# A change to a kernel

A Trainium2 kernel in raw Bass. Each change is traced through the code before it is run; then its result is given, and at the end why.

## The inputs

The reference program's inputs, by name, type and shape:

~~~text
x: float32 [4, 750, 128]
L0_tok_Wl: float32 [124, 128]
L0_tok_bl: float32 [124]
L0_tok_bias: float32 [128]
L0_tok_Wc: float32 [512, 128, 31]
L0_tok_bc: float32 [512]
L0_tok_W2: float32 [128, 512]
L0_tok_b2: float32 [128]
L0_attn_W_qkv: float32 [128, 192]
L0_attn_W_out: float32 [64, 128]
L0_attn_b_out: float32 [128]
L0_ffn_Wa: float32 [3, 160, 160]
L0_ffn_ba: float32 [3, 160]
L0_ffn_Ws: float32 [3, 160, 160]
L0_ffn_bs: float32 [3, 160]
L1_attn_k: float32 [8, 128, 60, 60]
L1_attn_v: float32 [8, 128, 60, 60]
L1_attn_w_qkvs: float32 [128, 128]
L1_attn_fc_w: float32 [128, 128]
L1_attn_fc_b: float32 [128]
L1_attn_gamma: float32 [128]
L1_attn_beta: float32 [128]
L1_ffn_router_w: float32 [64, 128]
L1_ffn_bias: float32 [64]
L1_ffn_shared_w_gate: float32 [2, 64, 128]
L1_ffn_shared_w_up: float32 [2, 64, 128]
L1_ffn_shared_w_down: float32 [2, 128, 64]
L1_ffn_w_gate: float32 [64, 64, 128]
L1_ffn_w_up: float32 [64, 64, 128]
L1_ffn_w_down: float32 [64, 128, 64]
~~~

## The kernel

This version passes the check below. Parts that the changes do not touch are left out, as marked.

~~~python
from contextlib import ExitStack, contextmanager
import numpy as np
import concourse.bass as bass
from concourse import mybir
F32 = mybir.dt.float32
F16 = mybir.dt.float16
ALU = mybir.AluOpType
ACT = mybir.ActivationFunctionType
AX = mybir.AxisListType.X
B, T_IN, C = 4, 750, 128
HEADS, TAPS = 4, 31
HID = 512
MC = HID // 128
T = T_IN - TAPS + 1
P = 120
R = T // P
HALF = T // 2
LEFT = (TAPS - 1) // 2
WT = 94
WIN = WT + TAPS - 1
NW = 8
GW = 4
TP = NW * WT
KEYS = 7200
KW = 128
KT = KEYS // KW
TAIL = KEYS - KT * KW
CH = 4 * KW
NCH = KEYS // CH
TILES = KT + 1
CHUNKS = NCH + 1
MAXIMA = NCH * R + 1
E, FF, TOPK = 64, 64, 6
CAP = int(B * T * TOPK * 2.0 / E)
PAIRS = E // 2
NSEQ = PAIRS + 1
MT = 480
NMC = B * T // MT
# ... lines 39 to 42 left out
X_SCALE = 16.0
# ... lines 44 to 63 left out
def layer_order(b):
    steps = side_steps(b)
    slots = 3 * MC * 4
    for i in range(slots):
        first, last = 2, slots
# ... lines 69 to 74 left out
        for kind, at, what, k in steps:
# ... lines 76 to 82 left out
PAIR_S = {x: n + 1 for n, x in enumerate([("transpose", 0), ("value", 0)] + [("score", r) for r in range(R)]
                                         + [("transpose", 1)])}
# ... lines 85 to 90 stand in the diff
    def link(self, ins):
        ins.then_inc(self.sem, 1)
# ... lines 93 to 105 stand in the diff
    def take(self, *shape, dtype=F32):
        n = int(np.prod(shape))
        words = n if dtype == F32 else (n + 1) // 2
        assert self.at + words <= self.words, (self.at + words, self.words)
        piece = self.tensor[:, self.at:self.at + words]
        self.at += words
        if dtype != F32:
            piece = piece.bitcast(dtype)[:, 0:n]
        if len(shape) == 2:
            piece = piece.rearrange("p (a b) -> p a b", a=shape[0])
        if len(shape) == 3:
            piece = piece.rearrange("p (a b c) -> p a b c", a=shape[0], b=shape[1])
        return piece
def tower(nc, d, out, stop_after=9):
    ctx = ExitStack()
    with ctx:
        def sb(name, shape, dt=F32):
            return ctx.enter_context(nc.sbuf_tensor(name, shape, dt))
        def sem(name):
            return ctx.enter_context(nc.semaphore(name))
        ps = ctx.enter_context(nc.psum_tensor("ps", [128, 8, 512], F32))
        h = sb("h", [P, B * R, C])
        xres = sb("xres", [P, B * R, C])
        gates = sb("gates", [128, B * T], F16)
        ident = sb("ident", [128, 128])
        ones = sb("ones", [128, 128])
        ones16 = sb("ones16", [128, 128], F16)
        causal = sb("causal", [P, P])
        before = sb("before", [P, P], F16)
# ... lines 135 to 137 left out
        rows = sb("rows", [P, 6, C])
        rw_sb = sb("rw_sb", [128, E])
        rb_sb = sb("rb_sb", [1, E])
        g0 = sb("g0", [128, 128])
        m0 = sb("m0", [128, 128])
        g1 = sb("g1", [128, 128])
        m1 = sb("m1", [128, 128])
        zrow = sb("zrow", [1, 512], F16)
        carry = sb("carry", [P, E])
        stats = sb("stats", [P, R, 6])
        mv = sb("mv", [P, R, 2])
        rstd = sb("rstd", [P, R])
# ... lines 150 to 152 left out
        idle = sb("idle", [P, 1])
# ... lines 154 to 156 left out
        den = sb("den", [P, R])
        rden = sb("rden", [P, R])
# ... lines 159 to 170 left out
        region_k.at = 0
# ... lines 172 to 175 left out
        q_hi = region_b.take(B, T, dtype=F16)
        q_lo = region_b.take(B, T, dtype=F16)
# ... lines 178 to 184 left out
        region_c = Region(sb("region_c", [128, 8060]), 8060)
# ... lines 186 to 188 left out
        wo_sb = region_c.take(128)[0:64]
        w1_sb = region_c.take(128)
# ... lines 191 to 197 stand in the diff
        prT = region_c.take(T)[0:P]
        at_c = region_c.at
        region_c.at = 0
        wc_f = [region_c.take(WPIECE) for _ in range(2)]
        region_c.at = 0
        p_hi = [region_c.take(T, dtype=F16) for _ in range(2)]
        p_lo = [region_c.take(T, dtype=F16) for _ in range(2)]
        region_c.at = at_c
# ... lines 206 to 224 left out
        region_c.at = at_c
# ... lines 226 to 228 left out
        vf_tail = region_c.take(TAIL)
        shift = [region_c.take(R, P, dtype=F16)[0:P] for _ in range(2)]
# ... lines 231 to 267 stand in the diff
        s = {n: sem(n) for n in names}
        s_wc = [sem(f"wc_in{u}") for u in range(2)]
# ... lines 270 to 274 left out
        def bank(n, parts=128):
            return ps[0:parts, n]
        def two(n, parts=128):
            return ps[0:parts, n:n + 2, 0:HALF]
        def halves(ap):
            return ap.rearrange("p (a b) -> p a b", a=2)
        def stage_end(eng, n):
            eng.drain()
            eng.sem_inc(s["stage"], 1)
            eng.wait_ge(s["stage"], 5 * n)
# ... lines 285 to 288 left out
        def taps_of(n):
            odd = 8 - n % 2
            piece = wc_f[n % 2][:, 0:(8 + odd) * 128].rearrange("p (t c) -> p t c", c=128)
# ... lines 292 to 297 stand in the diff
            (wq_sb, "WqT"), (wk_sb, "WkT"), (wv_sb, "WvT"), (wo_sb, "Wo"),
            (w1_sb, "W1"), (fc_sb, "fcT"), (bc_sb, "bc"), (w2_sb, "W2T"), (causal, "causal"),
            (before, "before"), (rw_sb, "rwT"), (rb_sb, "rb"),
# ... lines 301 to 306 left out
        def _(sp):
            sp.dma_start(xt, d["xT"][0]).then_inc(s["x_in"], 16)
            for dst, name in mix_loads:
                sp.dma_start(dst[:], d[name]).then_inc(s["mix_in"], 16)
            for dst, name in const_loads:
                sp.dma_start(dst[:], d[name]).then_inc(s["const_in"], 16)
            for n, name in enumerate(row_loads):
                sp.dma_start(rows[:, n, :], d[name].partition_broadcast(P)).then_inc(s["const_in"], 16)
# ... lines 315 to 360 left out
        def _(pool):
# ... lines 362 to 377 left out
            for n in range(2 * MC):
                m, half = divmod(n, 2)
# ... lines 380 to 392 left out
            def power_of_variance(n):
                pool.wait_ge(s["var_ready"], n)
                own.link(g.tensor_tensor(vare[:], mv[:, :, 1], eps[:], ALU.add))
                g.tensor_tensor(rstd[:], vare[:], power[:], ALU.pow).then_inc(s["rstd_ready"], 1)
# ... lines 397 to 399 left out
            for b in range(B):
# ... lines 401 to 410 left out
                def split(c2, u):
                    at = bass.ds(c2 * (2 * CH) + u * CH, CH)
                    pool.wait_ge(s_kf[u], 16 * ((NCH // 2) * b + c2 + 1))
                    pool.wait_ge(s["ones_ready"], 1)
                    own.link(g.tensor_copy(kh[:, at], kf[u]))
                    g.tensor_tensor(kl[:, at], kf[u], kh[:, at], ALU.subtract).then_inc(s["klo_ready"], 1)
                if b == 0:
                    for c in range(NCH):
                        for k, (what, r) in enumerate(ATTN_STEPS):
                            if what == "norm" and k // 2 == c - 1:
# ... lines 421 to 429 stand in the diff
                hi, lo = ((wg_hi, wg_lo), (wu_hi, wu_lo), (wd_hi, wd_lo))[n // NWP]
                pool.wait_ge(s_wf[n % 2], 16 * (n // 2 + 1))
                own.link(g.tensor_scalar(wf[n % 2], wf[n % 2], X_SCALE, None, ALU.mult))
# ... lines 433 to 441 stand in the diff
            def low_part(n, u):
                pool.wait_ge(s["a_hi_ready"], n + 1)
                g.tensor_tensor(a_lo[u], ac[u], a_hi[u], ALU.subtract).then_inc(s["a_lo_ready"], 1)
# ... lines 445 to 450 left out
        def _(act):
# ... lines 452 to 457 left out
            def mix(b, what, k):
# ... lines 459 to 465 left out
                elif what == "band":
                    act.wait_ge(s["shared_full"], SHARED[MIX, b, what, k])
                    a.activation(bandT, bank(SB, WIN)[:, 0:HEADS * WT], ACT.Copy).then_inc(s["shared_free"], 1)
                elif what == "split":
# ... lines 470 to 473 left out
                    a.activation(ys[b % 2][2][0], xsum, ACT.Copy).then_inc(s["y_hi_done"], 1)
            def attn(b, what, k):
                bk = attn_banks(b)
                if (what, k) in PAIR_S and what != "value":
                    if what == "score":
# ... lines 479 to 482 left out
                        if k >= 3:
                            last = a.activation(pr[:, HALF:(k + 1) * P], bank(bk + 1, P)[:, 0:(k - 2) * P],
# ... lines 485 to 491 stand in the diff
                    a.activation(halves(qg), two(bk + 2), ACT.Copy).then_inc(s["t_free"], 1)
                elif (what, k) == ("query", 1):
                    act.wait_ge(s["t_full"], NT * b + PAIR_T[what, k])
                    a.activation(halves(q_hi[:, b, :]), two(bk + 2), ACT.Copy).then_inc(s["q_hi_done"], 1)
# ... lines 496 to 501 left out
            def weights(n):
                m, half = divmod(n, 2)
# ... lines 504 to 532 left out
            def exponentials(b, t, u, parts=KW):
# ... lines 534 to 539 left out
                a.activation(halves(p_hi[u][0:parts]), st, ACT.Exp).then_inc(s["p_hi_ready"], 1)
                a.activation(st, st, ACT.Exp).then_inc(s["exp_sum"], 1)
            def values_high(b, c, parts=KW):
                n = CHUNKS * b + 1 + c
                act.wait_ge(s["vps_ready"], 2 + n + 1)
                if isinstance(c, int) and c < 0:
                    a.activation(v_hi[b % 2][0:TAIL, KT, 0:C], bank(5, TAIL)[:, 0:C], ACT.Copy
                                 ).then_inc(s["vh_ready"], 1)
                else:
# ... lines 549 to 554 stand in the diff
                    attn(B - 1, what, k)
                values_high(0, c)
            for b in range(B):
                exponentials(b, 0, 0)
# ... lines 559 to 585 stand in the diff
            def silu(n, u):
                act.wait_ge(s["gate_ps"], n + 1)
                act.wait_ge(s["up_free"], n + 1)
                a.activation(sg[u], bank(3 * u)[:, 0:MT], ACT.Silu, scale=1 / X_SCALE).then_inc(s["silu_done"], 1)
            def high_part(n, u):
                act.wait_ge(s["a_ready"], n + 1)
                act.wait_ge(s["down_done"], n + 1)
                a.activation(a_hi[u], ac[u], ACT.Copy).then_inc(s["a_hi_ready"], 1)
# ... lines 594 to 606 left out
        def _(dve):
# ... lines 608 to 645 left out
            def weights(n):
                m, half = divmod(n, 2)
# ... lines 648 to 666 left out
            def product_done(b, m, p):
                dve.wait_ge(s["prod_full"], 3 * (MC * b + m) + p + 1)
                if p == 0:
                    own.link(v.tensor_scalar(even_sb, bank(0)[:, 0:HALF + 1], 1 / W_SCALE, None, ALU.mult))
                    dve.sem_inc(s["prod_free"], 1)
                elif p == 1:
# ... lines 673 to 676 left out
                    dve.sem_inc(s["prod_free"], 1)
                    selu(b, m, 0, z_even)
                else:
                    own.link(v.scalar_tensor_tensor(out=z_odd, in0=bank(2)[:, 0:HALF], scalar=1 / W_SCALE,
                                                    in1=z_odd, op0=ALU.mult, op1=ALU.add))
                    dve.sem_inc(s["prod_free"], 1)
                    selu(b, m, 1, z_odd)
            def down(b, k):
                dve.wait_ge(s["shared_full"], SHARED[DOWN, b, "h", k])
                own.link(v.tensor_tensor(h[:, b * R + 3 * k:b * R + 3 * k + 3, :],
# ... lines 687 to 693 stand in the diff
                v.memset(idle[:], 0.0)
                for r in range(R):
# ... lines 696 to 706 stand in the diff
                if (what, k) == ("norm", 0):
                    layer_norm(xn, x, 3 * b + 1)
                    dve.sem_inc(s["xn_ready"], 1)
# ... lines 710 to 714 left out
                elif what == "score":
# ... lines 716 to 723 left out
                    dve.sem_inc(s["nmax_ready"], 1)
# ... lines 725 to 738 left out
                    dve.sem_inc(s["xn_ready"], 1)
# ... lines 740 to 766 left out
            def maximum_of(b, c, r):
                dve.wait_ge(s["mx_ps"], MAXIMA * b + 1 + R * c + r + 1)
                bk = 7 if b == 0 and r % 2 == 0 else 4
                v.tensor_reduce(mxk[:, r, bass.ds(c + 1, 1)], bank(bk, P), AX, ALU.max).then_inc(s["mx_free"], 1)
            def values_low(b, c):
                dve.wait_ge(s["vh_ready"], CHUNKS * b + 1 + c + 1)
                v.tensor_tensor(v_lo[b % 2][:, bass.ds(c * 4, 4), 0:C], bank(5).rearrange("p (t c) -> p t c", c=C),
                                v_hi[b % 2][:, bass.ds(c * 4, 4), 0:C], ALU.subtract).then_inc(s["vl_ready"], 1)
# ... lines 775 to 779 left out
            def prepare_tail(b):
                dve.wait_ge(s["vh_ready"], CHUNKS * b + 1)
                v.tensor_tensor(v_lo[b % 2][0:TAIL, KT, 0:C], bank(5, TAIL)[:, 0:C], v_hi[b % 2][0:TAIL, KT, 0:C],
                                ALU.subtract).then_inc(s["vl_ready"], 1)
                dve.wait_ge(s["mx_ps"], MAXIMA * b + 1)
                v.tensor_reduce(mxk[:, :, 0], bank(4, P)[:, 0:R * TAIL].rearrange("p (r k) -> p r k", r=R),
                                AX, ALU.max).then_inc(s["mx_free"], 1)
            def shifts(b):
                dve.wait_ge(s["mx_free"], 1 + MAXIMA * (b + 1))
                own.link(v.tensor_reduce(nm[:], mxk, AX, ALU.max, negate=True))
# ... lines 790 to 795 stand in the diff
                    maximum_of(0, c, r)
# ... lines 797 to 801 left out
            shifts(0)
# ... lines 803 to 816 stand in the diff
                    last = v.reciprocal(rden[:, r:r + 1], ps[0:P, 6 + r // 3, o + C:o + C + 1])
                own.link(last)
                for r in range(R):
                    o = (r % 3) * (C + 1)
                    x = xres[:, b * R + r, :]
                    last = v.scalar_tensor_tensor(out=x, in0=ps[0:P, 6 + r // 3, o:o + C],
# ... lines 823 to 883 stand in the diff
            def product(n, u, m):
# ... lines 885 to 890 left out
                dve.wait_ge(s["down_done"], n + 1)
# ... lines 892 to 898 stand in the diff
                own.link(v.scalar_tensor_tensor(out=ac[0], in0=sg[0], scalar=A_SCALE * 0.5 / X_SCALE,
                                                in1=bank(1)[:, 0:MT], op0=ALU.mult, op1=ALU.mult))
                dve.sem_inc(s["up_free"], 1)
                dve.sem_inc(s["a_ready"], 1)
# ... lines 903 to 909 left out
                dve.sem_inc(s["fin_ready"], 1)
        @block.tensor
        def _(pe):
            mm = nc.tensor.matmul
# ... lines 914 to 944 left out
            def attn(b, what, k):
                bk = attn_banks(b)
# ... lines 947 to 956 left out
                if what == "transpose":
                    pe.wait_ge(s["xn_ready"], 2 * b + k + 1)
                    src = xn if k == 0 else xres[:, b * R:(b + 1) * R, :]
                    for r in range(R):
                        last = nc.tensor.transpose(bank(bk + r // 3)[:, (r % 3) * P:(r % 3 + 1) * P], src[:, r, :],
                                                   ident[0:P, 0:P])
# ... lines 963 to 981 stand in the diff
                    for t in range(k + 1):
                        last = nc.tensor.transpose(bank(bk + 2 + t // 3, P)[:, (t % 3) * P:(t % 3 + 1) * P],
                                                   pr[:, t * P:(t + 1) * P], ident[0:P, 0:P])
# ... lines 985 to 1011 left out
            for n, (what, k) in enumerate(MIX_STEPS):
                mix(0, what, k)
                if n == 1:
# ... lines 1015 to 1018 left out
                    mm(bank(6)[:, 384:512], w1_sb, fc_sb, start=True, stop=True).then_inc(s["wprod_ps"], 1)
            pe.wait_ge(s["wprod_sb"], 1)
            for b in range(B):
                for m, p, quarter, steps in layer_order(b):
                    conv(b, m, p, quarter)
                    for kind, at, what, k in steps:
# ... lines 1025 to 1027 left out
                            attn(at, what, k)
                        if kind == DOWN:
# ... lines 1030 to 1040 stand in the diff
                for t in range(4):
                    last = mm(bank(5)[:, t * C:(t + 1) * C], vf[u][:, t * KW:(t + 1) * KW], m1[:],
                              start=True, stop=True)
                last.then_inc(s["vps_ready"], 1)
            def maximum_of(b, c2, u, r):
                pe.wait_ge(s["klo_ready"], 2 + CHUNKS * b + 2 * c2 + u + 2)
                pe.wait_ge(s["mx_free"], MAXIMA * b + 1 + R * (2 * c2 + u) + r + (b > 0))
                bk = 7 if b == 0 and r % 2 == 0 else 4
                mm(bank(bk, P), q_hi[:, b, r * P:(r + 1) * P], k_hi[b % 2][:, bass.ds(c2 * (2 * CH) + u * CH, CH)],
                   start=True, stop=True).then_inc(s["mx_ps"], 1)
            def prepare_tail(b):
                pe.wait_ge(s_tail, 32 * (b + 1))
                pe.wait_ge(s["vl_ready"], CHUNKS * b + 1)
                mm(bank(5, TAIL)[:, 0:C], vf_tail, m1[:], start=True, stop=True).then_inc(s["vps_ready"], 1)
                pe.wait_ge(s["klo_ready"], 2 + CHUNKS * b + 1)
# ... lines 1056 to 1060 left out
            def key_scores(b, t, u, parts=KW):
                first = isinstance(t, int) and t < 2
# ... lines 1063 to 1112 left out
            for b in range(B):
                pe.wait_ge(s["klo_ready"], 2 + CHUNKS * (b + 1))
                pe.wait_ge(s["vl_ready"], 1 + CHUNKS * (b + 1))
                pe.wait_ge(s["shift_ready"], b + 1)
                key_scores(b, 0, 0)
# ... lines 1118 to 1123 stand in the diff
                    for t in range(8):
                        if last and t == 7:
                            key_scores(b, KT, 0, TAIL)
                        else:
                            key_scores(b, 8 * i + t + 1, (t + 1) % 2)
                        u = t // 4
                        if b + 1 < B:
                            maximum_of(b + 1, i, u, (0, 2, 3, 5)[t % 4])
# ... lines 1132 to 1169 stand in the diff
            with pe.Fori(0, NMC) as c:
                xh, xl = x_hi[:, bass.ds(c * MT, MT)], x_lo[:, bass.ds(c * MT, MT)]
                gt = gates[:, bass.ds(c * MT, MT)]
# ... lines 1173 to 1218 left out
def _laid_out(i):
# ... lines 1220 to 1223 left out
    half = GW * WT
# ... lines 1225 to 1260 left out
    at = t + np.arange(TAPS) - LEFT
# ... lines 1262 to 1280 left out
~~~

## The check

Each version is built for the chip and then run in the instruction-level simulator with its race detector on. The run must end, and the outputs must be finite and agree with the reference within bounds. A version can fail by a data race, a semaphore race, a deadlock, NaN or inf, wrong values, a read of memory that it has not written, or a refusal by the build. The simulator fills memory that was never written with NaN and refuses most reads of bytes that still belong to an earlier tile. The race detector takes semaphore waits and drains, with what follows from them, as order. Queue order serves between TensorE's matmuls and transposes, except in the row-tile case below; on another engine it does not order a compute instruction's write after an earlier compute instruction's read, whatever the distance. It also counts as data races, when nothing orders them, two engines on one PSUM bank and 32-partition quadrant, reads included; two matmuls from different row tiles of one tiling mode into one bank and quadrant; and two Pool instructions in which different Q7 cores both read or both write the same 16 partitions, the cores being counted from each operand's start partition. A wait on an engine's compute instruction covers its earlier compute instructions. Most reads of SBUF or PSUM bytes last written under another tensor's name are refused, padding included.

## Change 1, to the kernel above

~~~diff
--- before.py
+++ after.py
@@ -85,6 +85,20 @@
 PAIR_T = {x: n + 1 for n, x in enumerate([("query", 0)] + [x for r in range(R) for x in (("turn", r), ("weigh", r))]
                                          + [("query", 1)])}
 NS, NT = len(PAIR_S), len(PAIR_T)
+EIGHTS = KEYS // KW // 8
+FIRST, LAST = 3, EIGHTS - 1
+POST_STEPS = [("dve", "sum", 0, 0), ("dve", "stats", 0, 0), ("dve", "gamma", 0, 2), ("dve", "beta", 0, 3),
+              ("dve", "add", 0, 4), ("dve", "stats", 1, 5), ("dve", "norm", 0, 6),
+              ("pe", "x", 0, 7), ("act", "x", 0, 8), ("pe", "x", 1, 11), ("act", "x", 1, 12), ("dve", "low", 0, 13),
+              ("pe", "logits", 0, 15), ("dve", "logits", 0, 16), ("act", "exp", 0, 17), ("dve", "exp", 0, 17),
+              ("dve", "top", 0, 18), ("dve", "choose", 0, 19), ("dve", "share", 0, 20),
+              ("pe", "place", 0, 23), ("dve", "place", 0, 23), ("dve", "gates", 0, 49),
+              ("pe", "gates", 0, 51), ("act", "gates", 0, 52), ("dve", "gates", 1, 53),
+              ("pe", "gates", 1, 55), ("act", "gates", 1, 56), ("dve", "gates", 2, 56)]
+POST_USE = {(what, k): n + 1 for n, (what, k) in enumerate((what, k) for e, what, k, _ in POST_STEPS if e == "pe")}
+NPOST = len(POST_USE)
+def post_steps(engine, slot=None):
+    return [(what, k) for e, what, k, at in POST_STEPS if e == engine and slot in (None, at)]
 class Order:
     def __init__(self, eng, sem):
         self.eng, self.sem, self.base, self.n = eng, sem, 0, 0
@@ -93,13 +107,13 @@
         self.n += 1
         self.eng.wait_ge(self.sem, self.base + self.n)
     @contextmanager
-    def loop(self, count, per):
-        before = self.base + self.n
-        with self.eng.Fori(0, count) as i:
+    def loop(self, first, end, per):
+        before = self.base + self.n - first * per
+        with self.eng.Fori(first, end) as i:
             self.base, self.n = before + i * per, 0
             yield i
             assert self.n == per, f"the body links {self.n} times, not {per}"
-        self.base, self.n = before + count * per, 0
+        self.base, self.n = before + end * per, 0
 class Region:
     def __init__(self, tensor, words):
         self.tensor, self.words, self.at = tensor, words, 0
@@ -191,7 +205,7 @@
         fc_sb = region_c.take(128)
         region_c.at = 0
         xn = region_c.take(R, C)[0:P]
-        xnT = region_c.take(T)
+        yT = region_c.take(T)
         qg = region_c.take(T)
         v0 = region_c.take(R, C)[0:P]
         pr = region_c.take(T)[0:P]
@@ -231,37 +245,40 @@
         mxk = region_c.take(R, CHUNKS)[0:P]
         region_c.at = at_c
         wf = [region_c.take(NSEQ * 128 // NWP) for _ in range(2)]
-        region_c.at = 0
-        region_c.take(R, C)
-        region_c.take(T)
-        hb = region_c.take(R, C)[0:P]
-        lg = region_c.take(R, E)[0:P]
+        region_c.at = 2 * T
+        xnT = region_c.take(T)
         probs = region_c.take(R, E + 2)[0:P]
         rep = region_c.take(R, E + 2)[0:P]
+        slot = rep
         top8 = region_c.take(R, 8)[0:P]
         top6 = region_c.take(R, 8)[0:P]
         msk = region_c.take(R, E, dtype=F16)[0:P]
         gate2 = region_c.take(R, 2 * E)[0:P]
-        slot = region_c.take(R, E)[0:P]
+        assert region_c.at <= at_c
+        router_end = region_c.at
+        region_c.at = region_c.words - T // 2
         g_tmp = region_c.take(T, dtype=F16)
         region_c.at = 0
+        ac = [region_c.take(MT) for _ in range(2)]
+        out_cm = region_c.take(MT)
+        assert region_c.at <= 2 * T
+        region_c.at = router_end
         sg = [region_c.take(MT) for _ in range(2)]
         su = [region_c.take(MT) for _ in range(2)]
-        ac = [region_c.take(MT) for _ in range(2)]
         a_hi = [region_c.take(MT, dtype=F16) for _ in range(2)]
         a_lo = [region_c.take(MT, dtype=F16) for _ in range(2)]
-        out_cm = region_c.take(MT)
         fin = region_c.take(MT // P, C)[0:P]
+        assert region_c.at <= region_c.words - T // 2
         band_dram = nc.dram_tensor("band_dram", [NW, WT, HEADS * WIN], F32).ap()
         names = """mix_in const_in ones_ready su_ready dve_own pool_own wprod_ps wprod_sb zero_ready zero_out
             x_in shifted exp_done w_ready band_written ysum_ready y_hi_done y_ready
             shared_full shared_free wc_hi_ready wc_lo_ready wc_sum wc_sum_hi wc_ready
             prod_full prod_free zneg_ready zexp_done z_ready h_ready
             s_full s_free t_full t_free nmax_ready xn_ready var_ready rstd_ready q_hi_done q_done
-            xT_ps xT_sb
+            post_full post_free
             klo_ready vps_ready vh_ready vl_ready mx_ps mx_free shift_ready
             st_ps p_hi_ready exp_sum lo_ready pv_done acc_ps acc_free wf_done
-            rl_ps rl_sh rl_exp pos_ps msk_ready gT_in gT_ps gT_hi gT_done x3_hi xm_done batch_done
+            shifted_logits logits_exp msk_ready gates_ready gates_hi
             gate_ps up_ps up_free silu_done a_ready a_hi_ready a_lo_ready down_done moe_ps
             out_cm_ready out_ps fin_ready fin_out
             stage""".split()
@@ -292,6 +309,10 @@
             return piece[:, 0:8], piece[:, 8:8 + odd]
         def attn_banks(b):
             return 4 if b + 1 < B else 0
+        def post_bank(b):
+            return 5
+        def first_eights(b):
+            return FIRST if b else 1
         SB = 3
         mix_loads = [(ident, "ident"), (wl_sb, "WlT"), (bl_sb, "bl"), (mask, "mask"), (tokb, "tok_bias")]
         const_loads = [
@@ -421,9 +442,15 @@
                                 power_of_variance(3 * (B - 1) + r + 1)
                         split(c // 2, c % 2)
                 else:
-                    with own.loop(NCH // 2, 2) as c2:
+                    for c in range(4):
+                        split(c // 2, c % 2)
+                        if b >= 2 and c % 2 == 0:
+                            power_of_variance(3 * B + 2 * (b - 2) + c // 2 + 1)
+                    with own.loop(2, NCH // 2, 2) as c2:
                         for u in range(2):
                             split(c2, u)
+            for n in range(2):
+                power_of_variance(3 * B + 2 * (B - 2) + n + 1)
             pool.wait_ge(s["acc_ps"], B - 1)
             for n in range(3 * NWP):
                 part = slice((n % NWP) * (NSEQ * 128 // NWP), (n % NWP + 1) * (NSEQ * 128 // NWP))
@@ -433,9 +460,8 @@
                 own.link(g.tensor_copy(hi[:, part], wf[n % 2]))
                 g.tensor_tensor(lo[:, part], wf[n % 2], hi[:, part], ALU.subtract).then_inc(s["wf_done"], 1)
             stage_end(pool, 1)
-            with own.loop(B, 2) as b:
-                for n in range(2):
-                    power_of_variance(3 * B + 2 * b + n + 1)
+            for n in range(2):
+                power_of_variance(3 * B + 2 * (B - 1) + n + 1)
             stage_end(pool, 2)
             if stop_after < 9:
                 return
@@ -485,7 +511,7 @@
                                                 ACT.Exp, bias=nm[:, k:k + 1], accum_out=sums[:, k, 1:2])
                     else:
                         act.wait_ge(s["s_full"], NS * b + PAIR_S[what, k])
-                        last = a.activation(halves(xnT), two(bk), ACT.Copy)
+                        last = a.activation(halves(yT), two(bk), ACT.Copy)
                     last.then_inc(s["s_free"], 1)
                 elif (what, k) == ("query", 0):
                     act.wait_ge(s["t_full"], NT * b + PAIR_T[what, k])
@@ -549,6 +575,20 @@
                     act.wait_ge(s["ones_ready"], 1)
                     a.activation(v_hi[b % 2][:, bass.ds(c * 4, 4), 0:C],
                                  bank(5).rearrange("p (t c) -> p t c", c=C), ACT.Copy).then_inc(s["vh_ready"], 1)
+            def post(b, what, k):
+                bk = post_bank(b)
+                half = slice(k * HALF, (k + 1) * HALF)
+                if what == "x":
+                    act.wait_ge(s["post_full"], NPOST * b + POST_USE[what, k])
+                    a.activation(xnT[:, half], bank(bk)[:, 0:HALF], ACT.Copy)
+                    a.activation(q_hi[:, b, half], bank(bk)[:, 0:HALF], ACT.Copy).then_inc(s["post_free"], 1)
+                elif what == "exp":
+                    act.wait_ge(s["shifted_logits"], b + 1)
+                    a.activation(probs[:, :, 0:E], probs[:, :, 0:E], ACT.Exp).then_inc(s["logits_exp"], 1)
+                elif what == "gates":
+                    act.wait_ge(s["post_full"], NPOST * b + POST_USE[what, k])
+                    a.activation(gates[0:E, b * T + k * HALF:b * T + (k + 1) * HALF], bank(bk, E)[:, 0:HALF], ACT.Copy)
+                    a.activation(g_tmp[E:128, half], ps[E:128, bk, 0:HALF], ACT.Copy).then_inc(s["gates_hi"], 1)
             values_high(0, -1)
             for c in range(NCH):
                 for what, k in ATTN_STEPS[2 * c:2 * c + 2]:
@@ -559,27 +599,27 @@
                 if b + 1 < B:
                     values_high(b + 1, -1)
                 exponentials(b, 1, 1)
-                def eight(i, ts):
+                def eight(i, ts=range(8)):
                     for t in ts:
                         exponentials(b, 8 * i + t, t % 2)
                         if t % 4 == 2 and b + 1 < B:
                             values_high(b + 1, 2 * i + t // 4)
+                        if b and isinstance(i, int):
+                            for what, k in post_steps("act", 8 * i + t):
+                                post(b - 1, what, k)
                 eight(0, range(2, 8))
-                with act.Fori(1, NCH // 2) as i:
-                    eight(i, range(8))
+                for i in range(1, first_eights(b)):
+                    eight(i)
+                with act.Fori(first_eights(b), LAST) as i:
+                    eight(i)
+                eight(LAST)
                 exponentials(b, KT, 0, TAIL)
+                if b:
+                    for what, k in post_steps("act", KT):
+                        post(b - 1, what, k)
             stage_end(act, 1)
-            with act.Fori(0, B) as b:
-                act.wait_ge(s["xT_ps"], b + 1)
-                a.activation(halves(xnT), two(0), ACT.Copy).then_inc(s["xT_sb"], 1)
-                act.wait_ge(s["rl_sh"], b + 1)
-                a.activation(probs[:, :, 0:E], lg, ACT.Exp).then_inc(s["rl_exp"], 1)
-                act.wait_ge(s["xT_sb"], b + 1)
-                a.activation(q_hi[:, b, :], xnT, ACT.Copy).then_inc(s["x3_hi"], 1)
-                act.wait_ge(s["gT_ps"], b + 1)
-                a.activation(halves(gates[0:E, bass.ds(b * T, T)]), two(2, E), ACT.Copy)
-                a.activation(halves(g_tmp[E:128]), ps[E:128, 2:4, 0:HALF], ACT.Copy
-                             ).then_inc(s["gT_hi"], 1)
+            for what, k in post_steps("act"):
+                post(B - 1, what, k)
             stage_end(act, 2)
             if stop_after < 9:
                 return
@@ -687,7 +727,7 @@
                                          bank(SB, P)[:, 0:3 * C].rearrange("p (r c) -> p r c", c=C),
                                          rows[:, 0:1, :].broadcast_to((P, 3, C)), ALU.add))
                 dve.sem_inc(s["shared_free"], 1)
-            def layer_norm(dst, src, n):
+            def statistics(src, n):
                 for r in range(R):
                     last = v.bn_stats(stats[:, r, :], src[:, r, :])
                 own.link(last)
@@ -696,11 +736,15 @@
                     last = v.bn_aggr(mv[:, r, :], stats[:, r, :])
                 last.then_inc(s["var_ready"], 1)
                 dve.wait_ge(s["var_ready"], n)
+            def normalise(dst, src, n):
                 dve.wait_ge(s["rstd_ready"], n)
                 for r in range(R):
                     last = v.tensor_scalar(dst[:, r, :], src[:, r, :], mv[:, r, 0:1], rstd[:, r:r + 1],
                                            ALU.subtract, ALU.mult)
                 own.link(last)
+            def layer_norm(dst, src, n):
+                statistics(src, n)
+                normalise(dst, src, n)
             def attn(b, what, k):
                 bk = attn_banks(b)
                 x = h[:, b * R:(b + 1) * R, :]
@@ -790,6 +834,87 @@
                 for r in range(R):
                     last = v.tensor_scalar(shift[b % 2][:, r, :], ident[0:P, 0:P], nm[:, r:r + 1], None, ALU.mult)
                 last.then_inc(s["shift_ready"], 1)
+            def post(b, what, k):
+                bk = post_bank(b)
+                x, y = xres[:, b * R:(b + 1) * R, :], h[:, b * R:(b + 1) * R, :]
+                if what == "sum":
+                    own.link(v.tensor_tensor(x, x, rows[:, 2:3, :].broadcast_to((P, R, C)), ALU.add))
+                elif what == "stats":
+                    statistics(x if k == 0 else y, 3 * B + 2 * b + k + 1)
+                elif what == "gamma":
+                    for r in range(R):
+                        last = v.scalar_tensor_tensor(out=x[:, r, :], in0=x[:, r, :], scalar=mv[:, r, 0:1],
+                                                      in1=rows[:, 3, :], op0=ALU.subtract, op1=ALU.mult)
+                    own.link(last)
+                elif what == "beta":
+                    dve.wait_ge(s["rstd_ready"], 3 * B + 2 * b + 1)
+                    for r in range(R):
+                        last = v.scalar_tensor_tensor(out=x[:, r, :], in0=x[:, r, :], scalar=rstd[:, r:r + 1],
+                                                      in1=rows[:, 4, :], op0=ALU.mult, op1=ALU.add)
+                    own.link(last)
+                elif what == "add":
+                    own.link(v.tensor_tensor(y, y, x, ALU.add))
+                elif what == "norm":
+                    normalise(x, y, 3 * B + 2 * b + 2)
+                    dve.sem_inc(s["xn_ready"], 1)
+                elif what == "low":
+                    dve.wait_ge(s["post_free"], NPOST * b + POST_USE["x", 1])
+                    own.link(v.tensor_tensor(q_lo[:, b, :], xnT, q_hi[:, b, :], ALU.subtract))
+                elif what == "logits":
+                    dve.wait_ge(s["post_full"], NPOST * b + POST_USE[what, k])
+                    logits = bank(bk, P)[:, 0:R * E].rearrange("p (r e) -> p r e", e=E)
+                    own.link(v.tensor_reduce(den[:], logits, AX, ALU.max))
+                    own.link(v.tensor_tensor(probs[:, :, 0:E], logits, den[:].unsqueeze(2).broadcast_to((P, R, E)),
+                                             ALU.subtract))
+                    dve.sem_inc(s["post_free"], 1)
+                    dve.sem_inc(s["shifted_logits"], 1)
+                    v.memset(probs[:, :, E:E + 2], -1.0)
+                    v.memset(top6, -1.0)
+                elif what == "exp":
+                    dve.wait_ge(s["logits_exp"], b + 1)
+                    own.link(v.tensor_reduce(den[:], probs[:, :, 0:E], AX, ALU.add))
+                    own.link(v.reciprocal(rden[:], den[:]))
+                    own.link(v.tensor_tensor(probs[:, :, 0:E], probs[:, :, 0:E],
+                                             rden[:].unsqueeze(2).broadcast_to((P, R, E)), ALU.mult))
+                elif what == "top":
+                    v.memset(idle[:], 0.0)
+                    for r in range(R):
+                        last = v.max(top8[:, r, :], probs[:, r, 0:E])
+                    own.link(last)
+                    own.link(v.tensor_copy(top6[:, :, 0:TOPK], top8[:, :, 0:TOPK]))
+                elif what == "choose":
+                    v.memset(idle[:], 0.0)
+                    for r in range(R):
+                        last = v.match_replace(rep[:, r, :], top6[:, r, :], probs[:, r, :], -2.0)
+                    own.link(last)
+                    own.link(v.tensor_scalar(msk, rep[:, :, 0:E], -1.5, None, ALU.is_lt))
+                    dve.sem_inc(s["msk_ready"], 1)
+                elif what == "share":
+                    own.link(v.tensor_reduce(den[:], top8[:, :, 0:TOPK], AX, ALU.add))
+                    own.link(v.tensor_scalar(den[:], den[:], 1e-9, None, ALU.add))
+                    own.link(v.reciprocal(rden[:], den[:]))
+                    own.link(v.tensor_tensor(probs[:, :, 0:E], probs[:, :, 0:E], msk, ALU.mult))
+                    own.link(v.tensor_tensor(probs[:, :, 0:E], probs[:, :, 0:E],
+                                             rden[:].unsqueeze(2).broadcast_to((P, R, E)), ALU.mult))
+                elif what == "place":
+                    dve.wait_ge(s["post_full"], NPOST * b + POST_USE[what, k])
+                    own.link(v.tensor_tensor(slot[:, :, 0:E], bank(bk, P)[:, 0:R * E].rearrange("p (r e) -> p r e", e=E),
+                                             carry[:].unsqueeze(1).broadcast_to((P, R, E)), ALU.add))
+                    v.tensor_scalar(slot[:, :, 0:E], slot[:, :, 0:E], float(CAP), X_SCALE, ALU.is_lt, ALU.mult)
+                    own.link(v.tensor_tensor(carry[:], carry[:], bank(bk, P)[:, R * E:R * E + E], ALU.add))
+                    dve.sem_inc(s["post_free"], 1)
+                elif (what, k) == ("gates", 0):
+                    for n in range(2):
+                        last = v.tensor_tensor(gate2[:, :, n * E:(n + 1) * E], slot[:, :, 0:E], probs[:, :, 0:E],
+                                               ALU.mult)
+                    own.link(last)
+                    dve.sem_inc(s["gates_ready"], 1)
+                elif what == "gates":
+                    half = slice((k - 1) * HALF, k * HALF)
+                    dve.wait_ge(s["gates_hi"], 2 * b + k)
+                    own.link(v.tensor_tensor(gates[E:128, b * T + (k - 1) * HALF:b * T + k * HALF],
+                                             ps[E:128, bk, 0:HALF], g_tmp[E:128, half], ALU.subtract))
+                    dve.sem_inc(s["post_free"], 1)
             prepare_tail(0)
             for c in range(NCH):
                 for r in range(3):
@@ -803,14 +928,25 @@
             for b in range(B):
                 if b + 1 < B:
                     prepare_tail(b + 1)
-                with dve.Fori(0, NCH // 2) as i:
+                def eight(i):
                     for t in range(8):
                         low_part(b, 8 * i + t, t % 2)
                         if b + 1 < B:
                             prepare(b + 1, 2 * i + t // 4, t % 4)
+                        if b and isinstance(i, int):
+                            for what, k in post_steps("dve", 8 * i + t):
+                                post(b - 1, what, k)
+                for i in range(first_eights(b)):
+                    eight(i)
+                with dve.Fori(first_eights(b), LAST) as i:
+                    eight(i)
+                eight(LAST)
                 if b + 1 < B:
                     shifts(b + 1)
                 low_part(b, KT, 0, TAIL)
+                if b:
+                    for what, k in post_steps("dve", KT):
+                        post(b - 1, what, k)
                 dve.wait_ge(s["acc_ps"], b + 1)
                 for r in range(R):
                     o = (r % 3) * (C + 1)
@@ -823,61 +959,8 @@
                                                   scalar=rden[:, r:r + 1], in1=x, op0=ALU.mult, op1=ALU.add)
                 last.then_inc(s["acc_free"], 1)
             stage_end(dve, 1)
-            f_links = 28
-            with own.loop(B, f_links) as b:
-                at = bass.ds(b * R, R)
-                own.link(v.tensor_copy(hb, xres[:, at, :]))
-                own.link(v.tensor_tensor(hb, hb, rows[:, 2:3, :].broadcast_to((P, R, C)), ALU.add))
-                layer_norm(xn, hb, 3 * B + 2 * b + 1)
-                own.link(v.tensor_tensor(xn, xn, rows[:, 3:4, :].broadcast_to((P, R, C)), ALU.mult))
-                own.link(v.tensor_tensor(xn, xn, rows[:, 4:5, :].broadcast_to((P, R, C)), ALU.add))
-                own.link(v.tensor_tensor(hb, xn, h[:, at, :], ALU.add))
-                layer_norm(xn, hb, 3 * B + 2 * b + 2)
-                dve.sem_inc(s["xn_ready"], 1)
-                own.link(v.tensor_copy(h[:, at, :], hb))
-                dve.wait_ge(s["rl_ps"], b + 1)
-                rl = bank(4, P)[:, 0:R * E].rearrange("p (r e) -> p r e", e=E)
-                own.link(v.tensor_reduce(den[:], rl, AX, ALU.max))
-                v.tensor_tensor(lg, rl, den[:].unsqueeze(2).broadcast_to((P, R, E)), ALU.subtract
-                                ).then_inc(s["rl_sh"], 1)
-                v.memset(probs[:, :, E:E + 2], -1.0)
-                v.memset(top6, -1.0)
-                dve.wait_ge(s["rl_exp"], b + 1)
-                own.link(v.tensor_reduce(den[:], probs[:, :, 0:E], AX, ALU.add))
-                own.link(v.reciprocal(rden[:], den[:]))
-                own.link(v.tensor_tensor(probs[:, :, 0:E], probs[:, :, 0:E],
-                                         rden[:].unsqueeze(2).broadcast_to((P, R, E)), ALU.mult))
-                v.memset(idle[:], 0.0)
-                for r in range(R):
-                    last = v.max(top8[:, r, :], probs[:, r, 0:E])
-                own.link(last)
-                own.link(v.tensor_copy(top6[:, :, 0:TOPK], top8[:, :, 0:TOPK]))
-                v.memset(idle[:], 0.0)
-                for r in range(R):
-                    last = v.match_replace(rep[:, r, :], top6[:, r, :], probs[:, r, :], -2.0)
-                own.link(last)
-                own.link(v.tensor_scalar(msk, rep[:, :, 0:E], -1.5, None, ALU.is_lt))
-                dve.sem_inc(s["msk_ready"], 1)
-                own.link(v.tensor_reduce(den[:], top8[:, :, 0:TOPK], AX, ALU.add))
-                own.link(v.tensor_scalar(den[:], den[:], 1e-9, None, ALU.add))
-                own.link(v.reciprocal(rden[:], den[:]))
-                own.link(v.tensor_tensor(probs[:, :, 0:E], probs[:, :, 0:E], msk, ALU.mult))
-                dve.wait_ge(s["pos_ps"], b + 1)
-                own.link(v.tensor_tensor(slot, bank(5, P)[:, 0:R * E].rearrange("p (r e) -> p r e", e=E),
-                                         carry[:].unsqueeze(1).broadcast_to((P, R, E)), ALU.add))
-                v.tensor_scalar(slot, slot, float(CAP), X_SCALE, ALU.is_lt, ALU.mult)
-                own.link(v.tensor_tensor(carry[:], carry[:], bank(5, P)[:, R * E:R * E + E], ALU.add))
-                own.link(v.tensor_tensor(slot, slot, probs[:, :, 0:E], ALU.mult))
-                rb = rden[:].unsqueeze(2).broadcast_to((P, R, E))
-                v.tensor_tensor(gate2[:, :, 0:E], slot, rb, ALU.mult)
-                own.link(v.tensor_tensor(gate2[:, :, E:2 * E], slot, rb, ALU.mult))
-                dve.sem_inc(s["gT_in"], 1)
-                dve.wait_ge(s["x3_hi"], b + 1)
-                own.link(v.tensor_tensor(q_lo[:, b, :], xnT, q_hi[:, b, :], ALU.subtract))
-                dve.wait_ge(s["gT_hi"], b + 1)
-                own.link(v.tensor_tensor(halves(gates[E:128, bass.ds(b * T, T)]), ps[E:128, 2:4, 0:HALF],
-                                         halves(g_tmp[E:128]), ALU.subtract))
-                dve.sem_inc(s["batch_done"], 1)
+            for what, k in post_steps("dve"):
+                post(B - 1, what, k)
             stage_end(dve, 2)
             if stop_after < 9:
                 return
@@ -892,7 +975,7 @@
                 v.tensor_tensor(ac[u], su[u], bank(3 * u + 2)[:, 0:MT], ALU.mult).then_inc(s["a_ready"], 1)
                 dve.wait_ge(s["a_ready"], n + 1)
                 dve.sem_inc(s["up_free"], 1)
-            with own.loop(NMC, 2) as c:
+            with own.loop(0, NMC, 2) as c:
                 n0 = NSEQ * c
                 dve.wait_ge(s["silu_done"], n0 + 1)
                 dve.wait_ge(s["up_ps"], n0 + 1)
@@ -963,19 +1046,19 @@
                 elif what == "query":
                     pe.wait_ge(s["s_free"], NS * b + PAIR_S["transpose", k])
                     for u in range(2):
-                        last = mm(bank(bk + 2 + u)[:, 0:HALF], (g0, g1)[k][:], xnT[:, u * HALF:(u + 1) * HALF],
+                        last = mm(bank(bk + 2 + u)[:, 0:HALF], (g0, g1)[k][:], yT[:, u * HALF:(u + 1) * HALF],
                                   start=True, stop=True)
                 elif what == "value":
                     for r in range(R):
-                        last = mm(bank(bk + r // 3, P)[:, (r % 3) * C:(r % 3 + 1) * C], xnT[:, r * P:(r + 1) * P],
+                        last = mm(bank(bk + r // 3, P)[:, (r % 3) * C:(r % 3 + 1) * C], yT[:, r * P:(r + 1) * P],
                                   m0[:], start=True, stop=True)
                 elif what == "score":
                     pe.wait_ge(s["t_free"], NT * b + PAIR_T["query", 0])
                     q = qg[:, k * P:(k + 1) * P]
-                    last = mm(bank(bk, P)[:, 0:min(k + 1, 3) * P], q, xnT[:, 0:min(k + 1, 3) * P],
+                    last = mm(bank(bk, P)[:, 0:min(k + 1, 3) * P], q, yT[:, 0:min(k + 1, 3) * P],
                               start=True, stop=True)
                     if k >= 3:
-                        last = mm(bank(bk + 1, P)[:, 0:(k - 2) * P], q, xnT[:, HALF:(k + 1) * P],
+                        last = mm(bank(bk + 1, P)[:, 0:(k - 2) * P], q, yT[:, HALF:(k + 1) * P],
                                   start=True, stop=True)
                 elif what == "turn":
                     pe.wait_ge(s["s_free"], NS * b + PAIR_S["score", k])
@@ -1030,11 +1113,35 @@
                             down(at, k)
             for k in range(2):
                 down(B - 1, k)
-            def transposes():
-                for r in range(R):
-                    last = nc.tensor.transpose(bank(r // 3)[:, (r % 3) * P:(r % 3 + 1) * P], xn[:, r, :],
-                                               ident[0:P, 0:P])
-                last.then_inc(s["xT_ps"], 1)
+            def post(b, what, k):
+                bk = post_bank(b)
+                n = NPOST * b + POST_USE[what, k]
+                if n > 1:
+                    pe.wait_ge(s["post_free"], n - 1)
+                if what == "x":
+                    pe.wait_ge(s["xn_ready"], 2 * B + b + 1)
+                    for r in range(3):
+                        last = nc.tensor.transpose(bank(bk)[:, r * P:(r + 1) * P], xres[:, b * R + 3 * k + r, :],
+                                                   ident[0:P, 0:P])
+                elif what == "logits":
+                    for r in range(R):
+                        o = bank(bk, P)[:, r * E:(r + 1) * E]
+                        mm(o, xnT[:, r * P:(r + 1) * P], rw_sb[:], start=True, stop=False)
+                        last = mm(o, ones[0:1, 0:P], rb_sb[:], start=False, stop=True)
+                elif what == "place":
+                    pe.wait_ge(s["msk_ready"], b + 1)
+                    for r in range(R + 1):
+                        o = bank(bk, P)[:, r * E:(r + 1) * E]
+                        for t in range(min(r + 1, R)):
+                            w = before if t == r else ones16[0:P, 0:P]
+                            last = mm(o, w[:] if t == r else w, msk[:, t, :], start=(t == 0),
+                                      stop=(t == min(r, R - 1)))
+                elif what == "gates":
+                    pe.wait_ge(s["gates_ready"], b + 1)
+                    for r in range(3):
+                        last = nc.tensor.transpose(bank(bk)[:, r * P:(r + 1) * P], gate2[:, 3 * k + r, :],
+                                                   ident[0:P, 0:P])
+                last.then_inc(s["post_full"], 1)
             def project(b, c2, u):
                 pe.wait_ge(s_vf[u], 16 * ((NCH // 2) * b + c2 + 1))
                 pe.wait_ge(s["vl_ready"], CHUNKS * b + 2 * c2 + u + 2)
@@ -1118,6 +1225,8 @@
                 if b:
                     pe.wait_ge(s["acc_free"], b)
                 zero_sums(True)
+                if b > 1:
+                    pe.wait_ge(s["post_free"], NPOST * (b - 1))
                 if b + 1 < B:
                     prepare_tail(b + 1)
                 def eight(i, last):
@@ -1132,38 +1241,31 @@
                         weigh(b, 8 * i + t, t % 2)
                         if b + 1 < B:
                             if t % 4 == 1:
+                                if b and isinstance(i, int):
+                                    used = NPOST * (b - 1) + len([n for n in range(8 * i + t) for _ in
+                                                                  post_steps("pe", n)])
+                                    if used:
+                                        pe.wait_ge(s["post_free"], used)
                                 project(b + 1, i, u)
                             elif t % 4 != 3:
                                 maximum_of(b + 1, i, u, (1, None, 4)[t % 4])
-                eight(0, False)
-                with pe.Fori(1, NCH // 2 - 1) as i:
+                        if b and isinstance(i, int):
+                            for what, k in post_steps("pe", 8 * i + t):
+                                if b + 1 < B:
+                                    pe.wait_ge(s["vl_ready"], CHUNKS * (b + 1) + 2 * i + u + 3)
+                                post(b - 1, what, k)
+                for i in range(first_eights(b)):
                     eight(i, False)
-                eight(NCH // 2 - 1, True)
+                if b:
+                    pe.wait_ge(s["post_free"], NPOST * (b - 1) + POST_USE["place", 0])
+                with pe.Fori(first_eights(b), LAST) as i:
+                    eight(i, False)
+                eight(LAST, True)
                 weigh(b, KT, 0, TAIL)
                 zero_sums(False).then_inc(s["acc_ps"], 1)
             stage_end(pe, 1)
-            with pe.Fori(0, B) as b:
-                pe.wait_ge(s["xn_ready"], 2 * B + b + 1)
-                transposes()
-                pe.wait_ge(s["xT_sb"], b + 1)
-                for r in range(R):
-                    o = bank(4, P)[:, r * E:(r + 1) * E]
-                    mm(o, xnT[:, r * P:(r + 1) * P], rw_sb[:], start=True, stop=False)
-                    last = mm(o, ones[0:1, 0:P], rb_sb[:], start=False, stop=True)
-                last.then_inc(s["rl_ps"], 1)
-                pe.wait_ge(s["msk_ready"], b + 1)
-                for r in range(R + 1):
-                    o = bank(5, P)[:, r * E:(r + 1) * E]
-                    for t in range(min(r + 1, R)):
-                        w = before if t == r else ones16[0:P, 0:P]
-                        last = mm(o, w[:] if t == r else w, msk[:, t, :], start=(t == 0), stop=(t == min(r, R - 1)))
-                last.then_inc(s["pos_ps"], 1)
-                pe.wait_ge(s["gT_in"], b + 1)
-                for r in range(R):
-                    last = nc.tensor.transpose(bank(2 + r // 3)[:, (r % 3) * P:(r % 3 + 1) * P], gate2[:, r, :],
-                                               ident[0:P, 0:P])
-                last.then_inc(s["gT_ps"], 1)
-                pe.wait_ge(s["batch_done"], b + 1)
+            for what, k in post_steps("pe"):
+                post(B - 1, what, k)
             stage_end(pe, 2)
             if stop_after < 9:
                 return
~~~

### Trace

1. Hunks in order.
- Constants: `EIGHTS`=7200//128//8=7, `FIRST`=3, `LAST`=6. `POST_STEPS` places the router work of batch b-1 on slots 0..56 of batch b. `POST_USE` is x0:1, x1:2, logits:3, place:4, gates0:5, gates1:6, so `NPOST`=6.
- `Order.loop` takes first and end.
- `yT` takes over the name of the attention `xnT`. New `xnT`, `probs`, `rep`, `gate2` start at word 2T of region_c, and `g_tmp` takes its last T//2 words.
- Semaphores: `post_full`, `post_free`, `shifted_logits`, `logits_exp`, `gates_ready`, `gates_hi` replace the stage 2 set.
- `post_bank` is bank 5; `first_eights` is 1 or 3.
- Pool: `power_of_variance` between splits.
- ACT: `post`, unrolled eights, last batch after stage 1.
- DVE: `layer_norm` is split in two. `post` works in place on `xres` and `h`.
- PE: `post` in bank 5, with extra waits before `project`.

2. Space. T=720, R=6. at_c = 768+720+720+768+720+720 = 4416. Router: 1440+720=2160, probs 2556, rep 2952, top8 3000, top6 3048, msk 3240, gate2 4008, which is below 4416. MoE: 4008+960+960+480+480+512=7400, below 8060-360=7700. `ac` and `out_cm` end at 1440. p_hi and p_lo end exactly at 2T=1440, where `xnT` begins. All asserts hold. Whether stage 1 input buffers reach word 7700 depends partly on left-out lines.

3. `Order.loop`. Pool enters `own.loop(2, 7, 2)` with count N; `before`=N-4, and on the first trip i=2 gives base N. At the end, before+14=N+10 equals five trips of two. For `loop(0, NMC, 2)` the form is the old one. Closed.

4. Pool counts. Pool b=2 splits keys while DVE is in batch 1, whose posts are for batch 0: n=3B+0+{1,2}. Pool b=3 gives batch 1; the pair after the loop gives batch 2; the pair after stage 1 gives batch 3. Does the first wait block PE? `power` follows split 0. It needs DVE slot 0, and `maximum_of` at PE slot 0 needs only split 0. The second follows split 2 and needs DVE slot 5, which needs chunks 0 and 1. No cycle.

5. `post_free` counts. Increments are ACT x0, ACT x1, DVE logits, DVE place, DVE gates1, DVE gates2: six. Two engines increment it, but PE use n waits for n-1, so increment n follows increment n-1. Closed as a semaphore race.

6. Bank 5. `vl_ready` begins at 1, as `1 + CHUNKS * (b + 1)` shows, and the tail adds one, so chunk c complete is CHUNKS*b'+c+3. PE posts sit at slots 7, 11, 15, 23, 51, 55, all t%4==3, after `project` of their chunk, and wait for `2 * i + u + 3`: chunk complete. In the other direction, at slot 9 used=1, at 13 used=2, at 17 used=3, at 53 used=5, and the Fori is preceded by a wait for place. `prepare_tail` of b>1 waits 6*(b-1). The slot 53 wait needs DVE slot 53 to get past `prepare(.., 1)`, whose body is left out; ACT gives `vh_ready` only at t%4==2, so the low half would not fit there. No bank conflict shown.

7. Router data inside a batch. ACT writes `xnT` and q_hi half by half, then x1's increment reaches DVE `low`, and PE logits wait for it as well. DVE `sub` of the logits is linked before `shifted_logits`. The two memsets are covered by the later links before `match_replace`. `slot = rep` is overwritten after the linked mask. `g_tmp` halves are re-used only after PE's next use, which waited for the DVE read. `xn_ready` runs 2B+b+1 after eight attention increments. Closed.

8. Start of the posts: `xres`. At the end of DVE batch b-1, six `scalar_tensor_tensor` with `out=x` and `in1=x`, x=`xres[:, b * R + r, :]`, are issued, and `last.then_inc(s["acc_free"], 1)`. No DVE wait follows there. The next batch's slot 0 issues `v.tensor_tensor(x, x, rows[:, 2:3, :]...)`, which reads and overwrites the same rows; its `own.link` waits only afterwards. What orders it after the six?

9. For b=1 and b=2: DVE runs `prepare_tail(b + 1)`, which waits for `mx_ps` at `MAXIMA * b + 1`. PE's tail matmuls come after `pe.wait_ge(s["acc_free"], b)`. The chain DVE acc_free, PE, `mx_ps`, DVE orders the sum. Closed for batches 0 and 1.

10. For b=3: `if b + 1 < B` is false, so no `prepare_tail` and no `prepare`. Only `low_part(3, 0, 0)` stands between. It can wait for the exponentials of tile 0. PE issues `key_scores(b, 0, 0)` before `if b: pe.wait_ge(s["acc_free"], b)`; its printed waits are `klo_ready`, `vl_ready` and `shift_ready` 4, and `shifts(3)` ran before `low_part(2, KT, ...)`, before the six. ACT's `exponentials(b, 0, 0)` needs only those scores and the buffers freed by `weigh(2, KT)`, which precedes `acc_ps` 3. `key_scores(3, 1, 1)` is after the acc_free wait, but serves tile 1. So nothing printed carries acc_free=3 back to DVE before the sum.

11. Could `low_part` itself wait on DVE's own semaphore? Its body is left out. The old loop around it was plain `dve.Fori`, not `own.loop`, and `own.loop` is what keeps link counts right in a loop, so no link sits in it. A re-use wait on `p_lo[0]` concerns `weigh(2, KT)`, older than the six.

12. Does queue order serve? The sum writes rows that the six instructions read as `in1`; the check says queue order on a non-TensorE engine does not order a compute instruction's write after an earlier compute instruction's read. The Trainium skill's VectorE page likewise says the DRAIN between DVE ops does not make a same-engine read-after-write safe. Before the change, `stage_end(dve, 1)` with its drain stood between; the last batch still has it. Batch 2 does not.

13. Rank. The unordered `xres` accesses of batch 2 at b=3, slot 0, come on every schedule, because the missing edge is in the program. Counts, banks and space closed as far as printed. The forecast is a data race on `xres` between the final attention update of batch 2 and the in-place `sum`; the remaining doubt is an unseen wait in `low_part`, `exponentials` or `key_scores`.

Verdict before the run: it fails with a data race (chance of passing: 17 in 100).

### Result

The version failed with a data race.

~~~text
RaceCondition: Single-core race (core 0)
READ(xres) without proper synchronization with prior op WRITE(xres) which is DVE instruction #1610, but this READ is only synchronized with DVE instructions through #1609.
Prior Instruction I-5679 : DVE TensorScalarPtr wait:S[dve_own]>=437 out=[dt.float32@xres_set+1536:[[3072, 120], [1, 128]]] in=[dt.float32@ps_set+3072:[[4096, 120], [1, 128]], dt.float32@rden_set:[[6, 120], [1, 1]], dt.float32@xres_set+1536:[[3072, 120], [1, 128]]] op0=AluOpType.mult reverse0=False op1=AluOpType.add reverse1=False apply_transpose=False is_tensor_scalar_addr=False is_scalar_tensor_tensor=True is_tensor_tensor_scan=False negate_second_output=False 
Current Instruction I-5687 : DVE TensorTensor out=[dt.float32@xres_set+1536:[[3072, 120], [1, 768]]] in=[dt.float32@xres_set+1536:[[3072, 120], [1, 768]], dt.float32@rows_set+256:[[768, 120], [0, 6], [1, 128]]] op=AluOpType.add  update:S[dve_own]++1
~~~

## Trying a fix

Step 10 found it. Offset 1536 is row 12, batch 2; current instruction I-5687, the `sum`, reads six rows that prior I-5679, DVE #1610, begins writing, ordered only through #1609. The `sum` must wait for `acc_free` at `b + 1`, which also covers the other five updates.

~~~diff
--- before.py
+++ after.py
@@ -839,4 +839,5 @@
                 x, y = xres[:, b * R:(b + 1) * R, :], h[:, b * R:(b + 1) * R, :]
                 if what == "sum":
+                    dve.wait_ge(s["acc_free"], b + 1)
                     own.link(v.tensor_tensor(x, x, rows[:, 2:3, :].broadcast_to((P, R, C)), ALU.add))
                 elif what == "stats":
~~~

The sixth update of each batch raises `acc_free` to `b + 1`, and a wait on it covers the five before it. The increment comes from earlier DVE instructions, so no deadlock arises, and later increments follow the wait on DVE. `own` counts and space are unchanged. The wait also orders the reads of `rden` before `exp` rewrites it. The remaining risk is a second fault in bank 5 or in region aliasing in left-out lines. Chance of passing: 84 in 100.

The patched version passed the check.

The pass confirms that the missing edge was the fault and that the added wait deadlocks nothing; the patched version was not run on a chip. The patch cures the fault: the wait counts the batch's own sixth update. For batches 0 and 1, and for batch 3 after its drain, the order already stood, so nothing is given up there. The printed code shows no other place to mend.

## Why change 1 failed

The check decides the case: only waits, drains and what follows from them order two DVE instructions that touch the same bytes, so queue order leaves a DVE read after a DVE write open. Before the change, `stage_end(dve, 1)` protected these lines: its drain stood between every batch's last updates and the router work.

On a chip: the Trainium skill's VectorE page says the pipeline DRAIN does not make such a read safe, but measured that one intervening DVE op removes the stale read. `low_part(3, 0, 0)` stands between, its body unprinted, so harm is unlikely (not run).

The trace in hindsight. Steps 8, 9, 10 and 12 decided it, and they hold: the missing self-wait, the detour through `mx_ps` for batches 0 and 1, its absence at b=3, and queue order that does not serve. Step 12 put the write after an earlier read first; the message reports the read after the write, which the same step also covers. Steps 10 and 11 leaned on left-out bodies of `low_part`, `exponentials` and `key_scores`; the failure settles that no unseen wait orders the pair. Step 6 inferred the fit of the low half from a `prepare` whose body is left out; the patched version, which adds only the wait, settles bank 5 and the counts for the simulator. The trace named no second fault, and the pass shows none.

To carry over. When work moves from behind a stage drain into a pipelined loop, look for the edge from the engine's own last reads and writes separately for each iteration, above all the last one, where an `if b + 1 < B` block that may have carried the order by accident in the others is missing.
